# A change to a kernel

A Trainium2 kernel in raw Bass. Each change is traced through the code before it is run; then its result is given, and at the end why.

## The inputs

From the reference program:

~~~python
kernel_name = 'mk_xattn_ffn_d2_seqx_r4_a27e50'
~~~

The reference program's inputs, by name, type and shape:

~~~text
x: float32 [8, 256, 256]
ctx_1024: float32 [8, 256, 256]
mask_Bx1xSxS2_bf1: bool [8, 1, 256, 256]
L0_xattn_Wq: float32 [256, 256]
L0_xattn_bq: float32 [256]
L0_xattn_Wk: float32 [256, 256]
L0_xattn_bk: float32 [256]
L0_xattn_Wv: float32 [256, 256]
L0_xattn_bv: float32 [256]
L0_xattn_Wo: float32 [256, 256]
L0_xattn_bo: float32 [256]
L0_ffn_gate_w: float32 [256, 8]
L0_ffn_w1: float32 [8, 256, 1024]
L0_ffn_w2: float32 [8, 1024, 256]
L1_xattn_wq: float32 [256, 256]
L1_xattn_bq: float32 [256]
L1_xattn_wk: float32 [256, 256]
L1_xattn_bk: float32 [256]
L1_xattn_wv: float32 [256, 256]
L1_xattn_bv: float32 [256]
L1_xattn_wo: float32 [256, 256]
L1_xattn_bo: float32 [256]
L1_xattn_time_decay: float32 []
L1_ffn_wq: float32 [256, 256]
L1_ffn_bq: float32 [256]
L1_ffn_wk: float32 [256, 256]
L1_ffn_bk: float32 [256]
L1_ffn_wv: float32 [256, 256]
L1_ffn_bv: float32 [256]
L1_ffn_wo: float32 [256, 256]
L1_ffn_bo: float32 [256]
L1_ffn_ln1_g: float32 [256]
L1_ffn_ln1_b: float32 [256]
L1_ffn_ln2_g: float32 [256]
L1_ffn_ln2_b: float32 [256]
L1_ffn_wr: float32 [256, 8]
L1_ffn_w1: float32 [8, 256, 1024]
L1_ffn_b1: float32 [8, 1024]
L1_ffn_w2: float32 [8, 1024, 256]
L1_ffn_b2: float32 [8, 256]
~~~

## The kernel

This version passes the check below. Parts that the changes do not touch are left out, as marked.

~~~python
import concourse.bass as bass
from concourse import mybir
from contextlib import ExitStack
F32 = mybir.dt.float32
BF16 = mybir.dt.bfloat16
U8 = mybir.dt.uint8
U32 = mybir.dt.uint32
ALU = mybir.AluOpType
ACT = mybir.ActivationFunctionType
AX = mybir.AxisListType
P = 128
NB = 8
T = 256
C = 256
TT = T // P
CT = C // P
NH = 16
HD = C // NH
NE = 8
FF = 1024
FT = FF // P
CAP0 = 64
SLOT = 512
ST = SLOT // P
NT = NB * TT
# ... lines 26 to 31 stand in the diff
ROUTE_STEPS = PICK_STEPS + 5 + 6 + 4
# ... lines 33 to 35 left out
Q_TERM = [0, 0, 1, 0, 2, 1]
# ... lines 37 to 43 stand in the diff
NCF = _at
def wait(eng, sem, value):
    if isinstance(value, int) and value <= 0:
        return
    eng.wait_ge(sem, value)
def alone(eng):
    eng.nop(nofuse=True)
class Steps:
    def __init__(self, eng, sem, base):
        self.eng, self.sem, self.base, self.k = eng, sem, base, 0
    def step(self, ins, by=1):
        ins.then_inc(self.sem, by)
        self.k += by
    def settle(self):
        self.eng.wait_ge(self.sem, self.base + self.k)
class Turn:
    def __init__(self, m, par, phase=0):
        self.m, self.par, self.phase = m, par, phase
        self.n = 2 * m + par
    def next(self, k=1):
        q = self.par + k
        return Turn(self.m + q // 2, q % 2, self.phase)
    def batch(self, layer):
        return self.n - NB * layer
    def done(self, ahead):
        k = self.n + ahead
        if isinstance(k, int):
            k = min(max(k, NB * self.phase), NB if self.phase == 0 else 3 * NB)
        return k
# ... lines 73 to 103 left out
def routed(layer, n):
    return n if layer == 0 else n - NB
# ... lines 106 to 116 stand in the diff
            return ctx.enter_context(nc.sbuf_tensor(name, shape, dt))
        def sem(name):
            return ctx.enter_context(nc.semaphore(name))
        Xall = sb("Xall", [P, NT, C])
        XNall = sb("XNall", [P, NT, C])
        XINT = sb("XINT", [P, CT * NE * SLOT])
        YALL = sb("YALL", [P, NB * (NE // 2) * C])
        STK = sb("STK", [P, 2 * 2 * NH * T], BF16)
        WREG = sb("WREG", [P, 2 * (CT * FF + FT * C)])
# ... lines 126 to 128 left out
        QS = [stk[:, r, 0] for r in range(2)]
        KS = [stk[:, r, 1] for r in range(2)]
# ... lines 131 to 134 left out
        def carve(region, start, *shape, dt=F32):
            size = 1
            for s in shape:
                size *= s
            v = region[:, start:start + (size if dt == F32 else size // (2 if dt == BF16 else 4))]
            if dt != F32:
                v = v.bitcast(dt)
            names = "abcdef"[:len(shape)]
            if len(shape) > 1:
                kw = {names[i]: shape[i] for i in range(1, len(shape))}
                v = v.rearrange(f"p ({' '.join(names)}) -> p {' '.join(names)}", **kw)
            return v
        CTX = [carve(WREG, 512 * r, CT, T) for r in range(2)]
# ... lines 148 to 153 stand in the diff
        XRS = carve(WREG, 7168, TT, C)
        OQ = carve(WREG, 7680, 2, T)
        MASKU = [carve(YALL, 256 * r, 2, TT, T, dt=U8) for r in range(2)]
        BMK = [carve(YALL, 512 + 512 * r, 2, TT, T, dt=BF16) for r in range(2)]
        GSEL = [carve(YALL, 2048 * (1 + r), TT, NE, CAP0) for r in range(2)]
        XST = [carve(YALL, 6144 + 512 * r, TT, C) for r in range(2)]
# ... lines 160 to 166 stand in the diff
        CHOSEN = carve(YALL, 7680, T)[0:NB * NE]
        POS = carve(YALL, 7936, T)[0:NB * NE]
# ... lines 169 to 179 left out
        LOC = carve(XINT, 5376, 2, NT, NE)
# ... lines 181 to 194 stand in the diff
        ONES = sb("ONES", [P, P])
        POWH = sb("POWH", [P, TT])
        def cst(name):
# ... lines 198 to 207 stand in the diff
        NMT = sb("NMT", [NPART * NH, T], BF16)
# ... lines 209 to 225 left out
        PS = [ctx.enter_context(nc.psum_tensor(f"PS{i}", [P, 512], F32)) for i in range(2)]
        PTT = [ctx.enter_context(nc.psum_tensor(f"PTT{i}", [P, 2, 512], F32)) for i in range(2)]
        PO = ctx.enter_context(nc.psum_tensor("PO", [P, 512], F32))
        PM = ctx.enter_context(nc.psum_tensor("PM", [P, 512], F32))
        nm_bf = PO[:, :].bitcast(BF16)[0:NPART * NH, 2 * T:3 * T]
        s_const = sem("const_loaded")
        s_x0 = sem("x_first_loaded")
        s_x = sem("x_loaded")
        s_w = [sem(f"attn_weights_loaded{i}") for i in range(3)]
        s_ctx = [sem(f"ctx_loaded{r}") for r in range(2)]
        s_msk = [sem(f"mask_loaded{r}") for r in range(2)]
# ... lines 237 to 241 left out
        g_mask = sem("mask_converted")
        g_rstd = sem("rstd_ready")
        g_copy = sem("router_input_kept")
# ... lines 245 to 251 stand in the diff
        v_lnr = sem("router_norm_step")
        v_xn = sem("attn_input_ready")
        v_xr = sem("router_input_ready")
# ... lines 255 to 259 left out
        v_res = sem("residual_added")
        a_split = sem("parts_rounded")
        a_exp = sem("probs_ready")
        p_a = sem("projection_written")
        p_s = sem("scores_written")
# ... lines 265 to 267 left out
        p_wo = sem("attn_out_ready")
# ... lines 269 to 275 stand in the diff
        v_gsel = sem("gather_matrix_ready")
# ... lines 277 to 287 left out
        s_lnp = sem("norm_params_loaded")
# ... lines 289 to 295 left out
        v_out = sem("output_rows_ready")
        s_out = sem("output_stored")
        block = ctx.enter_context(nc.Block())
        def nln(layer, n):
            return 5 * n if layer < 2 else 13 * n - (13 - 5) * 2 * NB
        def nrt(k, layer):
            return 5 * k if layer == 0 else 7 * k - 2 * NB
        def expert_rounds(eng, first, step, layer):
            base = NE // 2 * layer
            first()
            step(base, 0, False)
# ... lines 307 to 317 left out
        def _(sp):
            def held(sem, value):
                wait(sp, sem, value)
                alone(sp)
# ... lines 322 to 327 stand in the diff
                r = layer % 2
                sp.dma_start(WQKV[r][:, :, :, :], wqkv[layer].rearrange("w (a p) c -> p w a c", p=P)).then_inc(s_w[layer], 16)
# ... lines 330 to 335 stand in the diff
                if lc is not None:
                    held(v_nmt, t.n + 1)
                    sp.dma_start(QS[t.par][KSTK:KSTK + NPART, :, :], NMT[:, :]).then_inc(s_nml[t.par], 16)
# ... lines 339 to 344 left out
                if lp == 1:
                    held(v_wct, z.n - NB)
                    b = z.batch(1)
                    for dst, src in ((BPOS, posd), (BPRB, prbd)):
                        v = src.rearrange("(b i h) t -> b h i t", b=NB, h=2)
                        for half in range(2):
                            sp.dma_start(dst[half * 64:half * 64 + 64, :, :], v[b, half].partition_broadcast(64)).then_inc(s_bc, 16)
                if lp == 1 and isinstance(z.n, int) and z.n == NB + 1:
# ... lines 353 to 359 stand in the diff
                        for dst, w, term in ((QS, 0, Q_TERM), (KS, 1, K_TERM)):
                            sp.dma_start(dst[q.par][j * HD:(j + 1) * HD, :, :], QKP[term[j]][:, w, :, :]).then_inc(s_stk[q.par], 16)
# ... lines 362 to 370 stand in the diff
            def load_expert(e, m, par, layer):
                held(p_y, ST * (2 * m + par - 1))
                sp.dma_start(W1[par], w1[layer, e].rearrange("(a p) f -> p a f", p=P)).then_inc(s_ew[par], 16)
                sp.dma_start(W2[par], w2[layer, e].rearrange("(f p) c -> p f c", p=P)).then_inc(s_ew[par], 16)
# ... lines 375 to 377 left out
            sp.dma_start(posd, POS).then_inc(s_rows, 16)
            sp.dma_start(prbd, PTK).then_inc(s_rows, 16)
            with sp.Fori(1, NE // 2) as m:
                load_expert(2 * m, m, 0, 0)
# ... lines 382 to 387 stand in the diff
            half = NE // 2
# ... lines 389 to 419 left out
        def _(pool):
            nc.gpsimd.memset(ONES[:, :], 1.0).then_inc(g_const, 1)
            nc.gpsimd.memset(POWH[:, :], -0.5).then_inc(g_const, 1)
            def rstd(sem_ve, value):
                pool.wait_ge(sem_ve, value)
                nc.gpsimd.tensor_tensor(RSTD[:, :], VE[:, :], POWH[:, :], ALU.pow).then_inc(g_rstd, 1)
            pool.wait_ge(g_const, 2)
# ... lines 427 to 450 stand in the diff
                    convert_mask(q, 1)
# ... lines 452 to 457 stand in the diff
                for i in range(NT):
                    nc.gpsimd.indirect_dma_start(
                        out=zbuf, out_offset=bass.IndirectOffsetOnAxis(ap=IDX[0][:, k, i:i + 1], axis=0),
                        in_=XNall[:, i, :], in_offset=None, bounds_check=NE * SLOT - 1, oob_is_err=False).then_inc(s_scat, 16)
# ... lines 462 to 470 left out
        def _(act):
            def body(t, lp, la, ls, lc, lo):
# ... lines 473 to 489 stand in the diff
                    act.wait_ge(p_a, 4 * q.n + 3)
# ... lines 491 to 548 left out
            def step(layer):
                def go(m, par, last):
                    q = Turn(m, par)
                    if not last:
                        hidden(q.next().m, q.next().par, layer)
                        if layer == 1 and not (isinstance(m, int) and m > NE // 2 and par == 0):
                            turned(q.next(2).m, q.next(2).par)
                return go
# ... lines 557 to 560 left out
            def first():
# ... lines 562 to 566 left out
        def _(dve):
# ... lines 568 to 571 left out
                c.step(nc.vector.memset(VA[r][:, :, :, :], 0.0))
# ... lines 573 to 579 stand in the diff
            c.settle()
# ... lines 581 to 586 left out
            c.step(nc.vector.tensor_scalar(TDP[:, 0:3], TDB[:, :], -1.0, None, ALU.mult))
# ... lines 588 to 595 stand in the diff
            def norm_begin(src, sem, base):
                s = Steps(dve, sem, base)
                alone(dve)
                for a in range(TT):
                    s.step(nc.vector.bn_stats(STATS[:, a, :], src(a)))
                s.settle()
                alone(dve)
                for a in range(TT):
                    s.step(nc.vector.bn_aggr(MV[:, a, :], STATS[:, a, :]))
# ... lines 605 to 622 stand in the diff
                    return (2 * t.n + 2, t.n + NB + 3, 3 * t.n - 19)[lo]
                p = t.done(3)
                return p + max(0, p - 2 * NB) + (min(max(t.n - 1, 0), NB) if t.phase == 0 else NB + max(0, t.n - 1 - 2 * NB))
            def body(t, lp, la, ls, lc, lo):
                lr = routes(lo)
                z, q, y = t.next(3), t.next(2), t.next(-1)
                r = None if la is None else la % 2
                before = t.done(2) + 16 * t.done(1)
                powers = powers_before(t, lo)
                first = isinstance(t.n, int)
# ... lines 633 to 651 left out
                def turn_group(g):
                    dve.wait_ge(p_pv, 8 * t.n + 2 * g + 2)
                    if g == 0:
                        wait(dve, v_ot, HEAD_STEPS * t.n)
                    elif g == 2:
                        dve.wait_ge(v_ot, HEAD_STEPS * t.n + 5)
                    nc.vector.transpose(OQ[:, g % 2, :], PO[:, 0:T]).then_inc(v_ot, 1)
# ... lines 659 to 672 stand in the diff
                    dve.wait_ge(p_nm, t.n + 1)
# ... lines 674 to 682 stand in the diff
                        nc.vector.tensor_tensor(xv, xv, pv, ALU.add).then_inc(v_res, 1)
# ... lines 684 to 702 stand in the diff
                    b = y.batch(lr)
                    dve.wait_ge(v_res, t.n)
                    src = Xall if lr == 0 else UALL
                    rows = lambda a: src[:, b * TT + a, :]
                    st = norm_begin(rows, v_lnr, nrt(k, lr))
                if lp == 1:
                    dve.wait_ge(s_bc, 64 * (z.n - NB + 1))
                    wait(dve, p_comb, z.n - NB - 1)
                    nc.vector.scalar_tensor_tensor(WCT[z.par].rearrange("p i t -> p (i t)"), BPOS.rearrange("p i t -> p (i t)"),
                                                   cst("slot"), BPRB.rearrange("p i t -> p (i t)"),
                                                   ALU.is_equal, ALU.mult).then_inc(v_wct, 1)
                scores(1)
                if lc is not None:
                    turn_group(0)
# ... lines 717 to 727 stand in the diff
                    normalise(t, 0)
                if lp == 1:
                    dve.wait_ge(p_comb, z.n - NB + 1)
                    xv = Xall[:, bass.ts(z.batch(1), TT), :]
# ... lines 732 to 759 stand in the diff
                    nc.vector.tensor_copy(LOG[:, bass.ts(b, TT), :],
                                          PM[:, 0:TT * NE].rearrange("p (a e) -> p a e", a=TT)).then_inc(v_log, 1)
# ... lines 762 to 769 stand in the diff
                    nc.vector.tensor_tensor(
# ... lines 771 to 821 left out
            def expert_out(layer):
                def go(m, par, last):
                    e = 2 * m + par
                    for st in range(ST):
                        bk = (PS[0], PS[1], PO, PM)[st]
# ... lines 827 to 837 left out
                return go
# ... lines 839 to 845 stand in the diff
            s = Steps(dve, v_rt, 0)
# ... lines 847 to 858 left out
                s.step(nc.vector.tensor_tensor(EQ, EQ, cst("rev").unsqueeze(1).to_broadcast([P, NT, NE]), ALU.mult))
# ... lines 860 to 918 left out
# ... lines 919 to 925 stand in the diff
                if w == 0:
                    pe.wait_ge(a_bank, 3 * q.n + 1)
                    src = XNT
                elif la < 2:
                    pe.wait_ge(s_ctx[q.par], 16 * (q.m + 1))
                    src = CTX[q.par]
                else:
                    src = XNT
                bk = PS[1 - w]
# ... lines 935 to 939 left out
            def values(q, la):
                kv = XNT if la == 2 else CTX[q.par]
                for tk in range(TT):
                    for a in range(CT):
# ... lines 944 to 964 stand in the diff
                    if k < 2 and projected is not None:
# ... lines 966 to 986 stand in the diff
                if pr % 2 == 0:
                    wait(pe, v_ot, HEAD_STEPS * t.n + (-3, 1, 2, 6)[pr // 2])
# ... lines 989 to 994 left out
            def body(t, lp, la, ls, lc, lo):
                lr = routes(lo)
                z, q, y = t.next(3), t.next(2), t.next(-1)
                before = t.done(2) + 16 * t.done(1)
# ... lines 999 to 1006 stand in the diff
# ... lines 1007 to 1018 left out
                if la is not None:
                    project(q, la, 1)
# ... lines 1021 to 1029 stand in the diff
                    shifted(t, lc, 0)
                    for pr in range(NH // 2):
# ... lines 1032 to 1038 stand in the diff
                        if pr == 3 and lr is not None:
                            router_turn(y, lr)
                        if pr == 5 and lr is not None:
                            router_logits(y, lr)
# ... lines 1043 to 1049 stand in the diff
                        router_turn(y, lr)
# ... lines 1051 to 1059 left out
                elif lr is not None:
# ... lines 1061 to 1067 stand in the diff
                        ins = nc.tensor.transpose(PM[:, ct * T + a * P:ct * T + (a + 1) * P], XRS[:, a, ct * P:(ct + 1) * P], ident)
# ... lines 1069 to 1140 left out
            def step(layer):
                def go(m, par, last):
                    q = Turn(m, par)
                    if not last:
                        hidden(q.next().m, q.next().par, layer)
                    for st in range(ST):
                        outputs(m, par, layer, st)
                        if st == 2 and layer == 1 and not last and not (isinstance(m, int) and m > NE // 2 and par == 0):
                            turn_inputs(q.next(2).m, q.next(2).par)
                return go
# ... lines 1151 to 1156 left out
            def first():
# ... lines 1158 to 1161 left out
def layout(inputs):
    import numpy as np
    a = {k: np.asarray(v) for k, v in inputs.items()}
# ... lines 1165 to 1181 stand in the diff
    p = np.arange(P)
    def put(name, value):
        cf[:, CF[name][0]:CF[name][1]] = value
# ... lines 1185 to 1187 left out
    put("slot", (p % CAP0)[:, None])
# ... lines 1189 to 1203 stand in the diff
        "w2": c(np.stack([a["L0_ffn_w2"], a["L1_ffn_w2"]])), "b2": c(a["L1_ffn_b2"]),
    }
def kernel(**inputs):
# ... lines 1207 to 1210 left out
    args = [nc.dram_tensor(f"in_{n}", v.shape, mybir.dt.from_np(v.dtype), kind="ExternalInput").ap() for n, v in arrays.items()]
    args.append(nc.dram_tensor("out_0", (NB, T, C), F32, kind="ExternalOutput").ap())
# ... lines 1213 to 1215 left out
~~~

## The check

Each version is built for the chip and then run in the instruction-level simulator with its race detector on. The run must end, and the outputs must be finite and agree with the reference within bounds. A version can fail by a data race, a semaphore race, a deadlock, NaN or inf, wrong values, a read of memory that it has not written, or a refusal by the build. The simulator fills memory that was never written with NaN and refuses most reads of bytes that still belong to an earlier tile.

## Change 1, to the kernel above

~~~diff
--- before.py
+++ after.py
@@ -26,6 +26,8 @@
 TERMS = 6
 KSTK = TERMS * HD
 NPART = 3
+KDEC = 2 * NPART
+PAIRS = NH // 8
 TOPK_STEPS = 6 + 2 * (CAP0 // 8) + 4
 PICK_STEPS = 5 + 5 + 6
 HEAD_STEPS = 2 * (2 + 3)
@@ -37,7 +39,7 @@
 K_TERM = [0, 1, 0, 2, 0, 1]
 CF = {}
 _at = 0
-for _name, _w in (("ident", P), ("tri", P), ("iota", CAP0), ("slot", 1), ("rev", NE), ("base", NE),
+for _name, _w in (("ident", P), ("tri", P), ("iota", CAP0), ("slot", 1), ("rev", NE), ("base", NE), ("part", NPART),
                   ("keep", 2 * NE * NT)):
     CF[_name] = (_at, _at + _w)
     _at += _w
@@ -106,11 +108,12 @@
 def routes(lo):
     return None if lo == 1 else lo
 def bass_two_layer_cross_attention_moe(
-    nc, x, ctxT, maskp, cf, cb, wqkv, wo, bqk, bv, gates, td, lnp, w1, b1, w2, b2, out,
+    nc, x, ctxT, maskp, cf, cb, cd, wqkv, wo, bo, bqk, bv, gates, td, lnp, w1, b1, w2, b2, out,
 ):
     posd = nc.dram_tensor("slot_of_token", [NB * NE, T], F32, kind="Internal").ap()
     prbd = nc.dram_tensor("prob_of_token", [NB * NE, T], F32, kind="Internal").ap()
     zbuf = nc.dram_tensor("expert_inputs", [NE * SLOT, C], F32, kind="Internal").ap()
+    decay_rows = nc.dram_tensor("decay_rows", [KDEC, 2, T], BF16, kind="Internal").ap()
     ybuf = nc.dram_tensor("expert_outputs", [NE * SLOT, C], F32, kind="Internal").ap()
     with ExitStack() as ctx:
         def sb(name, shape, dt=F32):
@@ -148,6 +151,8 @@
         BPOS = carve(WREG, 1024, NE // 2, T)
         BPRB = carve(WREG, 2048, NE // 2, T)
         WCT = [carve(WREG, 3072 + 1024 * r, NE // 2, T) for r in range(2)]
+        CD = carve(WREG, 3072, 2, 2, T, dt=BF16)
+        DROW = carve(WREG, 3584, 2, T, dt=BF16)
         XNT = carve(WREG, 5120, CT, T)
         QK32 = carve(WREG, 5632, 2, TT, T)
         XNS = carve(WREG, 6656, TT, C)
@@ -160,7 +165,9 @@
         LNP = carve(YALL, 0, 4, C)
         UALL = carve(XINT, 0, NT, C)
         PT = [carve(XINT, 4096 + 1024 * r, 2, TT, T) for r in range(2)]
-        OT = carve(XINT, 6144, 4, T)
+        OT = carve(XINT, 6144, PAIRS, T)
+        OC = carve(XINT, 6656, T // 32, 2, HD)
+        DECAY = carve(XINT, 7680, TT, T)
         XRT = carve(XINT, 7168, CT, T)
         PTK = carve(YALL, 7168, T)[0:NB * NE]
         WORK = carve(YALL, 7424, T)[0:NB * NE]
@@ -181,14 +188,15 @@
         TMP = carve(XINT, 5632, 2, NT, NE)
         GOT = [carve(XINT, 4096 * w, NT, C) for w in range(2)]
         WQKV = [sb(f"WQKV{r}", [P, 3, CT, C]) for r in range(2)]
-        WO = [sb(f"WO{r}", [P, 4, C]) for r in range(2)]
+        WO = [sb(f"WO{r}", [P, PAIRS, C]) for r in range(2)]
+        BO = [sb(f"BO{r}", [P, C]) for r in range(2)]
         BQK = [sb(f"BQK{r}", [P, 2, CT]) for r in range(2)]
         BQ4 = [sb(f"BQ4{r}", [P, CT]) for r in range(2)]
         BV = [sb(f"BV{r}", [P, C]) for r in range(2)]
         GATE = sb("GATE", [P, 2, CT, NE])
         TD = sb("TD", [P, 1])
         cfs = sb("cfs", [P, NCF])
-        cbs = sb("cbs", [P, P + TT * T], BF16)
+        cbs = sb("cbs", [P, P + TT * T + TT * P], BF16)
         TDI = sb("TDI", [P, NPART, P], BF16)
         TDP = sb("TDP", [P, NPART + 2])
         TDB = sb("TDB", [P, NPART], BF16)
@@ -198,10 +206,14 @@
             return cfs[:, CF[name][0]:CF[name][1]]
         ident, tri = cst("ident"), cst("tri")
         identb = cbs[:, 0:P]
-        dist = cbs[:, P:].rearrange("p (a t) -> p a t", a=TT)
+        dist = cbs[:, P:P + TT * T].rearrange("p (a t) -> p a t", a=TT)
+        corr = cbs[:, P + TT * T:].rearrange("p (a t) -> p a t", a=TT)
         QKP = [sb(f"QKP{i}", [P, 2, CT, T], BF16) for i in range(NPART)]
         VA = [sb(f"VA{r}", [P, TT, NH, 32]) for r in range(2)]
-        RS = sb("RS", [P, 2 * T // 32])
+        RS = sb("RS", [P, 2, T // 32])
+        JUNK = sb("JUNK", [P, TT, 2, T], BF16)
+        PSEL = sb("PSEL", [KDEC, 1])
+        TDP6 = sb("TDP6", [KDEC, NPART])
         MX = sb("MX", [P, TT, NH])
         NM = sb("NM", [P, 2, TT, NH])
         NMP = sb("NMP", [P, TT, NPART, NH], BF16)
@@ -245,7 +257,15 @@
         v_const = sem("dve_constants")
         v_bank = sem("score_bank_read_dve")
         a_bank = sem("score_bank_read_act")
-        v_split = sem("parts_subtracted")
+        g_split = sem("parts_subtracted")
+        g_aff = sem("scaled")
+        g_xn = sem("attn_input_scaled")
+        g_xr = sem("router_input_scaled")
+        g_bo = sem("output_bias_added")
+        g_base = sem("output_base_ready")
+        v_decay = sem("decay_rows_ready")
+        s_dec = sem("decay_rows_stored")
+        s_drow = sem("decay_rows_loaded")
         v_nm = sem("negmax_step")
         v_nmt = sem("negmax_rows_ready")
         v_lnp = sem("prep_norm_step")
@@ -269,7 +289,6 @@
         p_rt = sem("router_input_turned")
         p_log = sem("logits_ready")
         p_comb = sem("combine_ready")
-        v_base = sem("output_base_ready")
         v_topk = sem("topk_step")
         a_topk = sem("router_exp_ready")
         p_topk = sem("topk_turned")
@@ -322,6 +341,7 @@
             sp.dma_start(Xall[:, 0:TT, :], x[0].rearrange("(a p) c -> p a c", p=P)).then_inc(s_x0, 16)
             sp.dma_start(cfs[:, :], cf).then_inc(s_const, 16)
             sp.dma_start(cbs[:, :], cb.bitcast(BF16)).then_inc(s_const, 16)
+            sp.dma_start(CD[0:KDEC], cd.bitcast(BF16)).then_inc(s_const, 16)
             sp.dma_start(TD[:, :], td.partition_broadcast(P)).then_inc(s_const, 16)
             sp.dma_start(GATE[:, :, :, :], gates.rearrange("l (a p) e -> p l a e", p=P)).then_inc(s_const, 16)
             def load_attn(layer):
@@ -330,6 +350,7 @@
                 sp.dma_start(BQK[r][:, :, :], bqk[layer]).then_inc(s_w[layer], 16)
                 sp.dma_start(BV[r][:, :], bv[layer].partition_broadcast(P)).then_inc(s_w[layer], 16)
                 sp.dma_start(WO[r][:, :, :], wo[layer]).then_inc(s_w[layer], 16)
+                sp.dma_start(BO[r][:, :], bo[layer].partition_broadcast(P)).then_inc(s_w[layer], 16)
             load_attn(0)
             def body(t, lp, la, ls, lc, lo):
                 z, q = t.next(3), t.next(2)
@@ -353,7 +374,7 @@
                     held(p_comb, 1)
                     sp.dma_start(LNP, lnp.partition_broadcast(P)).then_inc(s_lnp, 16)
                 if la is not None:
-                    held(v_split, 2 * (q.n + 1))
+                    held(g_split, 2 * (q.n + 1))
                     held(a_split, 2 * (q.n + 1))
                     held(p_st, 8 * (q.n - 1))
                     for j in range(TERMS):
@@ -362,9 +383,12 @@
             load_attn(1)
             for i in range(1, NB):
                 sp.dma_start(Xall[:, TT * i:TT * i + TT, :], x[i].rearrange("(a p) c -> p a c", p=P)).then_inc(s_x, 16)
+            held(v_decay, 1)
+            sp.dma_start(decay_rows, DROW[0:KDEC]).then_inc(s_dec, 16)
             attention_rounds_0(sp, body)
             sp.dma_start(zbuf.rearrange("(p k) c -> p k c", p=P), ZERO[:, :].unsqueeze(1).to_broadcast([P, NE * SLOT // P, C])).then_inc(s_zero, 16)
             held(p_wo, NB)
+            held(g_bo, NB)
             load_attn(2)
             held(g_copy, NB + 1)
             held(p_log, NB)
@@ -382,6 +406,11 @@
                 load_expert(2 * m + 1, m, 1, 0)
             held(s_rows, 32)
             held(p_y, ST * NE)
+            held(s_dec, 16)
+            for r in range(2):
+                for w, dst in ((0, QS), (1, KS)):
+                    sp.dma_start(dst[r][KSTK + NPART:KSTK + NPART + KDEC, :, :],
+                                 decay_rows[:, w].unsqueeze(1).to_broadcast([KDEC, NH, T])).then_inc(s_drow, 16)
             attention_rounds_12(sp, body)
             held(g_copy, 2 * NB + 1)
             held(p_log, 2 * NB)
@@ -427,24 +456,65 @@
             nc.gpsimd.memset(XNall[:, 0, 0:1], 0.0).then_inc(g_copy, 1)
             def convert_mask(q, which):
                 nc.gpsimd.tensor_scalar(BMK[q.par][:, which], MASKU[q.par][:, which], 1.0, BIG, ALU.subtract, ALU.mult).then_inc(g_mask, 1)
+            def affine(x, rows, before, done, count):
+                for i, op, sem in ((0, ALU.mult, g_aff), (1, ALU.add, done)):
+                    par = LNP[:, rows + i, :].unsqueeze(1).to_broadcast([P, TT, C])
+                    if i == 0:
+                        pool.wait_ge(*before)
+                    else:
+                        pool.wait_ge(g_aff, count + 1)
+                    nc.gpsimd.tensor_tensor(x, x, par, op).then_inc(sem, 1)
+            def affines_before(t):
+                if isinstance(t.n, int):
+                    return t.done(3) - 2 * NB + max(0, t.done(-1) - 2 * NB)
+                return 2 * t.n + 2 - 4 * NB
+            def add_output_bias(z, lp):
+                if isinstance(z.n, int) and z.n % NB == 0:
+                    pool.wait_ge(s_w[lp], 80)
+                if lp == 2:
+                    pool.wait_ge(v_xn, z.n + 1)
+                v = (UALL if lp == 2 else Xall)[:, bass.ts(z.batch(lp), TT), :]
+                if lp < 2:
+                    pool.wait_ge(v_xn, z.n + 1)
+                nc.gpsimd.tensor_tensor(v, v, BO[lp % 2][:, :].unsqueeze(1).to_broadcast([P, TT, C]), ALU.add).then_inc(g_bo, 1)
             def body(t, lp, la, ls, lc, lo):
                 lr = routes(lo)
-                z, q = t.next(3), t.next(2)
-                if la == 0:
-                    pool.wait_ge(s_msk[q.par], 16 * (q.m + 1))
-                    wait(pool, p_s, 16 * (q.n - 1))
-                    alone(pool)
-                    convert_mask(q, 0)
-                if lr is not None:
-                    y = t.next(-1)
-                    k = routed(lr, y.n)
-                    rstd(v_lnr, nrt(k, lr) + 5)
-                    pool.wait_ge(v_xr, k + 1)
-                    nc.gpsimd.tensor_copy(XNall[:, bass.ts(y.batch(lr), TT), :], XRS).then_inc(g_copy, 1)
-                if lp is not None:
+                z, q, y = t.next(3), t.next(2), t.next(-1)
+                aff = affines_before(t)
+                if lp in (0, 2):
                     rstd(v_lnp, nln(lp, z.n) + 5)
                     if lp == 2:
                         rstd(v_lnp, nln(lp, z.n) + 11)
+                        affine(XNS, 0, (v_xn, z.n + 1), g_xn, aff)
+                        aff = aff + 1
+                    add_output_bias(z, lp)
+                if la == 0:
+                    pool.wait_ge(s_msk[q.par], 16 * (q.m + 1))
+                    wait(pool, v_bank, t.done(2) + 16 * t.done(1))
+                    alone(pool)
+                    convert_mask(q, 0)
+                if la is not None:
+                    pool.wait_ge(a_split, 2 * q.n + 1)
+                    nc.gpsimd.tensor_tensor(QK32, QK32, QKP[0][:, :, :, :], ALU.subtract).then_inc(g_split, 1)
+                if lr is not None:
+                    k = routed(lr, y.n)
+                    rstd(v_lnr, nrt(k, lr) + 5)
+                if la is not None:
+                    pool.wait_ge(a_split, 2 * q.n + 2)
+                    nc.gpsimd.tensor_tensor(QKP[2][:, :, :, :], QK32, QKP[1][:, :, :, :], ALU.subtract).then_inc(g_split, 1)
+                if lr is not None:
+                    if lr == 2:
+                        affine(XRS, 2, (v_xr, k + 1), g_xr, aff)
+                        pool.wait_ge(g_xr, k + 1 - NB)
+                    else:
+                        pool.wait_ge(v_xr, k + 1)
+                    nc.gpsimd.tensor_copy(XNall[:, bass.ts(y.batch(lr), TT), :], XRS).then_inc(g_copy, 1)
+                if lo == 2:
+                    xv = Xall[:, bass.ts(y.batch(2), TT), :]
+                    nc.gpsimd.tensor_tensor(xv, xv, UALL[:, bass.ts(y.batch(2), TT), :], ALU.add).then_inc(g_base, 1)
+                if lp == 1:
+                    rstd(v_lnp, nln(lp, z.n) + 5)
+                    add_output_bias(z, lp)
                 if la == 0:
                     wait(pool, p_st, 8 * (q.n - 1))
                     alone(pool)
@@ -452,6 +522,7 @@
             attention_rounds_0(pool, body)
             attention_rounds_12(pool, body)
             pool.wait_ge(s_zero, 16)
+            pool.wait_ge(g_base, NB)
             pool.wait_ge(v_rt, ROUTE_STEPS)
             pool.wait_ge(g_copy, 2 * NB + 1)
             for k in range(2):
@@ -473,17 +544,17 @@
                 lr = routes(lo)
                 q = t.next(2)
                 def middle_parts():
-                    act.wait_ge(v_split, 2 * q.n + 1)
+                    act.wait_ge(g_split, 2 * q.n + 1)
                     nc.scalar.copy(QKP[1][:, :, :, :], QK32).then_inc(a_split, 1)
                 if la is not None:
                     r = la % 2
                     if isinstance(q.n, int) and q.n % NB == 0:
-                        act.wait_ge(v_const, 16 + q.n // NB)
-                        act.wait_ge(s_w[la], 64)
+                        act.wait_ge(v_const, 18 + q.n // NB)
+                        act.wait_ge(s_w[la], 80)
                     act.wait_ge(p_a, 4 * q.n + 1)
                     nc.scalar.copy(XNT.rearrange("p a t -> p (a t)"), PS[0][:, :]).then_inc(a_bank, 1)
                     act.wait_ge(p_a, 4 * q.n + 2)
-                    wait(act, v_split, 2 * q.n)
+                    wait(act, g_split, 2 * q.n)
                     for c in range(CT):
                         ins = nc.scalar.activation(QK32[:, 0, c, :], PS[1][:, c * T:(c + 1) * T], ACT.Identity, bias=BQ4[r][:, c:c + 1], scale=0.25)
                     ins.then_inc(a_bank, 1)
@@ -573,7 +644,7 @@
             c.settle()
             for r in range(2):
                 c.step(nc.vector.memset(VA[r][:, :, :, 0:1], 1.0))
-            dve.wait_ge(s_const, 64)
+            dve.wait_ge(s_const, 80)
             c.step(nc.vector.tensor_copy(TDB[:, 0:1], TD[:, :]))
             c.settle()
             c.step(nc.vector.tensor_tensor(TDP[:, 3:4], TD[:, :], TDB[:, 0:1], ALU.subtract))
@@ -588,8 +659,14 @@
             c.settle()
             for i in range(NPART):
                 c.step(nc.vector.tensor_scalar(TDI[:, i, :], identb, TDP[:, i:i + 1], None, ALU.mult))
+            part = CF["part"][0]
+            c.step(nc.vector.tensor_tensor(TDP6[:, :], TDP[0:KDEC, 0:NPART], cfs[0:KDEC, part:part + NPART], ALU.mult))
+            c.settle()
+            c.step(nc.vector.tensor_reduce(PSEL[:, :], TDP6[:, :], AX.X, ALU.add))
+            c.settle()
+            nc.vector.scalar_tensor_tensor(DROW[0:KDEC], CD[0:KDEC, 0], PSEL[:, :], CD[0:KDEC, 1], ALU.mult, ALU.add).then_inc(v_decay, 1)
             def quarter_bias(layer):
-                dve.wait_ge(s_w[layer], 64)
+                dve.wait_ge(s_w[layer], 80)
                 c.step(nc.vector.tensor_scalar(BQ4[layer % 2][:, :], BQK[layer % 2][:, 0, :], 0.25, None, ALU.mult))
                 c.settle()
             quarter_bias(0)
@@ -605,18 +682,14 @@
                 s.settle()
                 s.step(nc.vector.tensor_scalar(VE[:, :], MV[:, :, 1], EPS, None, ALU.add))
                 return s
-            def norm_end(dst, src, s, powers, done, affine):
+            def norm_end(dst, src, s, powers, done):
                 dve.wait_ge(g_rstd, powers)
                 for a in range(TT):
                     ins = nc.vector.tensor_scalar(dst[:, a, :], src(a), MV[:, a, 0:1], RSTD[:, a:a + 1], ALU.subtract, ALU.mult)
-                if affine is not None or done is None:
+                if done is None:
                     s.step(ins)
                     s.settle()
-                if affine is not None:
-                    s.step(nc.vector.tensor_tensor(dst, dst, LNP[:, affine, :].unsqueeze(1).to_broadcast([P, TT, C]), ALU.mult))
-                    s.settle()
-                    ins = nc.vector.tensor_tensor(dst, dst, LNP[:, affine + 1, :].unsqueeze(1).to_broadcast([P, TT, C]), ALU.add)
-                if done is not None:
+                else:
                     ins.then_inc(done, 1)
             def powers_before(t, lo):
                 if not isinstance(t.n, int):
@@ -659,14 +732,15 @@
                 def normalise(u, pair):
                     s = Steps(dve, v_ot, HEAD_STEPS * u.n + 5 * pair + 2)
                     s.settle()
-                    blocks = OQ.rearrange("p i (b d) -> p (i b) d", d=32)
-                    s.step(nc.vector.reciprocal(RS[:, :], blocks[:, :, 0]))
+                    blocks = OQ.rearrange("p i (b d) -> p i b d", d=32)
+                    s.step(nc.vector.reciprocal(RS[:, :, :], blocks[:, :, :, 0]))
                     s.settle()
-                    s.step(nc.vector.tensor_tensor(blocks, blocks, RS[:, :].unsqueeze(2).to_broadcast([P, 2 * T // 32, 32]), ALU.mult))
+                    s.step(nc.vector.tensor_tensor(OC.rearrange("p b i d -> p i b d"), blocks[:, :, :, 1:1 + HD],
+                                                   RS[:, :, :].unsqueeze(3).to_broadcast([P, 2, T // 32, HD]), ALU.mult))
                     s.settle()
                     if pair == 0:
                         wait(dve, p_wo, u.n)
-                    s.step(nc.vector.transpose(OT[:, 2 * pair:2 * pair + 2, :].rearrange("p i t -> p (i t)"), OQ.rearrange("p i t -> p (i t)")))
+                    s.step(nc.vector.transpose(OT[:, pair, :], OC.rearrange("p b i d -> p (b i d)")))
                 if lo is not None:
                     normalise(y, 1)
                 if lc is not None:
@@ -674,9 +748,31 @@
                     if not (first and t.n == 0):
                         dve.wait_ge(s_nml[y.par], 16 * (y.m + 1))
                     nc.vector.tensor_copy(NMT[:, :], nm_bf).then_inc(v_nmt, 1)
+                def prepared_rows(a):
+                    return Xall[:, z.batch(lp) * TT + a, :]
+                if lp in (0, 2):
+                    if lp == 0:
+                        dve.wait_ge(s_x0 if first and z.n == 0 else s_x, 16 if first and z.n == 0 else 112)
+                    else:
+                        dve.wait_ge(v_res, z.n - NB + 1)
+                        if first and z.n == 2 * NB:
+                            dve.wait_ge(s_lnp, 16)
+                    st = norm_begin(prepared_rows, v_lnp, nln(lp, z.n))
+                    if lp == 0:
+                        wait(dve, p_a, 4 * (z.n - 1) + 1)
+                        norm_end(XNS, prepared_rows, st, powers + 1, v_xn)
+                        powers = powers + 1
+                    else:
+                        norm_end(UALL[:, bass.ts(z.batch(lp), TT), :], prepared_rows, st, powers + 1, None)
+                        urows = lambda a: UALL[:, z.batch(lp) * TT + a, :]
+                        st = norm_begin(urows, v_lnp, nln(lp, z.n) + 6)
+                        dve.wait_ge(p_a, 4 * (z.n - 1) + 1)
+                        norm_end(XNS, urows, st, powers + 2, v_xn)
+                        powers = powers + 2
                 if lo is not None:
                     b = y.batch(lo)
                     dve.wait_ge(p_wo, t.n)
+                    dve.wait_ge(g_bo, t.n)
                     xv = Xall[:, bass.ts(b, TT), :]
                     pv = PM[:, :].rearrange("p (a c) -> p a c", a=TT)
                     if lo < 2:
@@ -684,19 +780,25 @@
                     else:
                         uv = UALL[:, bass.ts(b, TT), :]
                         nc.vector.tensor_tensor(uv, uv, pv, ALU.add).then_inc(v_res, 1)
-                        dve.wait_ge(v_res, t.n)
-                        nc.vector.tensor_tensor(xv, xv, uv, ALU.add).then_inc(v_base, 1)
-                if la is not None:
-                    dve.wait_ge(a_split, 2 * q.n + 1)
-                    nc.vector.tensor_tensor(QK32, QK32, QKP[0][:, :, :, :], ALU.subtract).then_inc(v_split, 1)
                 def scores(hp):
                     if ls is None:
                         return
+                    if hp == 0 and ls == 0:
+                        dve.wait_ge(g_mask, 2 * t.next().n + 1)
                     for a in range(TT):
                         k = 2 * hp + a
                         dve.wait_ge(p_s, 16 * t.next().n + k + 1)
-                        nc.vector.tensor_reduce(MX[:, a, 2 * hp:2 * hp + 2],
-                                                PS[(k + 1) % 2][:, :].rearrange("p (h k) -> p h k", h=2), AX.X, ALU.max).then_inc(v_bank, 1)
+                        bank = PS[(k + 1) % 2][:, :].rearrange("p (h k) -> p h k", h=2)
+                        if ls == 2:
+                            ins = nc.vector.tensor_reduce(MX[:, a, 2 * hp:2 * hp + 2], bank, AX.X, ALU.max)
+                        else:
+                            wait(dve, v_bank, before + max(k - 1, 0))
+                            alone(dve)
+                            for h in range(2):
+                                ins = nc.vector.tensor_tensor_reduce(
+                                    out=JUNK[:, a, h], in0=bank[:, h, :], in1=BMK[t.next().par][:, 0, a, :] if ls == 0 else DECAY[:, a, :],
+                                    scale=1.0, scalar=-3e38, op0=ALU.add, op1=ALU.max, accum_out=MX[:, a, 2 * hp + h:2 * hp + h + 1])
+                        ins.then_inc(v_bank, 1)
                 scores(0)
                 if lr is not None:
                     k = routed(lr, y.n)
@@ -717,11 +819,8 @@
                 if lr is not None:
                     dve.wait_ge(g_copy, k + 1)
                     powers = powers + 1
-                    norm_end(XRS, rows, st, powers, v_xr, 2 if lr == 2 else None)
+                    norm_end(XRS, rows, st, powers, v_xr)
                 scores(2)
-                if la is not None:
-                    dve.wait_ge(a_split, 2 * q.n + 2)
-                    nc.vector.tensor_tensor(QKP[2][:, :, :, :], QK32, QKP[1][:, :, :, :], ALU.subtract).then_inc(v_split, 1)
                 scores(3)
                 if lc is not None:
                     turn_group(1)
@@ -732,28 +831,14 @@
                     nc.vector.tensor_tensor(xv, xv, PM[:, :].rearrange("p (a c) -> p a c", a=TT), ALU.add).then_inc(v_comb, 1)
                     dve.wait_ge(v_comb, z.n - NB + 1)
                 scores(4)
-                if lp is not None:
-                    zb = z.batch(lp)
-                    if lp == 0:
-                        dve.wait_ge(s_x0 if first and z.n == 0 else s_x, 16 if first and z.n == 0 else 112)
-                    if lp == 2:
-                        dve.wait_ge(v_res, z.n - NB + 1)
-                        if first and z.n == 2 * NB:
-                            dve.wait_ge(s_lnp, 16)
-                    zrows = lambda a: Xall[:, zb * TT + a, :]
-                    st = norm_begin(zrows, v_lnp, nln(lp, z.n))
+                if lp == 1:
+                    st = norm_begin(prepared_rows, v_lnp, nln(lp, z.n))
                 scores(5)
                 if lc is not None:
                     turn_group(2)
-                if lp is not None:
-                    wait(dve, p_a, 4 * (z.n - 1) + 1)
-                    powers = powers + 1
-                    if lp < 2:
-                        norm_end(XNS, zrows, st, powers, v_xn, None)
-                    else:
-                        norm_end(UALL[:, bass.ts(zb, TT), :], zrows, st, powers, None, None)
-                        urows = lambda a: UALL[:, zb * TT + a, :]
-                        st = norm_begin(urows, v_lnp, nln(lp, z.n) + 6)
+                if lp == 1:
+                    dve.wait_ge(p_a, 4 * (z.n - 1) + 1)
+                    norm_end(XNS, prepared_rows, st, powers + 1, v_xn)
                 scores(6)
                 if lr is not None:
                     dve.wait_ge(p_log, k + 1)
@@ -762,8 +847,6 @@
                 scores(7)
                 if lc is not None:
                     turn_group(3)
-                if lp == 2:
-                    norm_end(XNS, urows, st, powers + 1, v_xn, 0)
                 if la is not None:
                     dve.wait_ge(p_a, 4 * q.n + 4)
                     wait(dve, p_pv, 8 * (q.n - 1))
@@ -839,7 +922,9 @@
             dve.wait_ge(s_rows, 32)
             expert_rounds(dve, lambda: None, expert_out(0), 0)
             for r in range(2):
-                nc.vector.memset(KS[r][KSTK:KSTK + 32, :, :], 1.0)
+                nc.vector.memset(KS[r][KSTK:KSTK + NPART, :, :], 1.0)
+            nc.vector.tensor_scalar(DECAY, dist, TD[:, :], -1.0, ALU.mult, ALU.mult).then_inc(v_decay, 1)
+            dve.wait_ge(v_decay, 2)
             attention_rounds_12(dve, body)
             dve.wait_ge(v_log, 2 * NB)
             dve.wait_ge(p_wo, 3 * NB)
@@ -919,7 +1004,7 @@
         @block.tensor
         def _(pe):
             mm = nc.tensor.matmul
-            pe.wait_ge(s_const, 64)
+            pe.wait_ge(s_const, 80)
             pe.wait_ge(v_const, 15)
             def project(q, la, w):
                 r = la % 2
@@ -944,21 +1029,9 @@
                         ins = mm(PS[1][:, tk * C:(tk + 1) * C], kv[:, a, tk * P:(tk + 1) * P], WQKV[la % 2][:, 2, a, :],
                                  start=(a == 0), stop=(a == CT - 1))
                 ins.then_inc(p_a, 1)
-            def bias(outv, layer, par, which, tile):
-                if which == 0:
-                    rhs = (BMK[par][:, 0, tile, :] if layer == 0 else dist[:, tile, :]).unsqueeze(1).to_broadcast([P, 2, T])
-                else:
-                    rhs = BMK[par][:, 1] if layer == 0 else dist
-                if layer == 0:
-                    mm(outv, identb, rhs, start=True, stop=True, skip_group_check=True)
-                elif layer == 1:
-                    for i in range(NPART):
-                        mm(outv, TDI[:, i, :], rhs, start=(i == 0), stop=True, skip_group_check=True)
-            def scores(q, la, hp, before, projected):
+            def scores(q, hp, before, projected):
                 if hp == 0:
                     pe.wait_ge(s_stk[q.par], 192 * (q.m + 1))
-                    if la == 0:
-                        pe.wait_ge(g_mask, 2 * q.n + 1)
                 for a in range(TT):
                     k = 2 * hp + a
                     bk = PS[(k + 1) % 2]
@@ -966,21 +1039,29 @@
                         pe.wait_ge(a_bank, projected + 2 + k)
                     else:
                         pe.wait_ge(v_bank, before + max(k - 1, 0))
-                    bias(bk[:, :].rearrange("p (h k) -> p h k", h=2), la, q.par, 0, a)
                     for h in range(2):
                         ins = mm(bk[:, h * T:(h + 1) * T], QS[q.par][0:KSTK, 2 * hp + h, a * P:(a + 1) * P],
-                                 KS[q.par][0:KSTK, 2 * hp + h, :], start=(la == 2), stop=True, skip_group_check=True)
+                                 KS[q.par][0:KSTK, 2 * hp + h, :], start=True, stop=True)
                     ins.then_inc(p_s, 1)
             def shifted(t, lc, pr):
                 if pr == 0 and lc == 0:
                     pe.wait_ge(g_mask, 2 * (t.n + 1))
+                if pr == 0 and lc == 1 and isinstance(t.n, int):
+                    pe.wait_ge(s_drow, 64)
+                rows = KSTK + NPART + (KDEC if lc == 1 else 0)
                 wait(pe, a_exp, 8 * t.n + pr - 1)
                 for h in range(2):
-                    bk = PTT[pr % 2][:, h, :].rearrange("p (a t) -> p a t", a=TT)
-                    bias(bk, lc, t.par, 1, None)
+                    flat = PTT[pr % 2][:, h, :]
+                    bk = flat.rearrange("p (a t) -> p a t", a=TT)
+                    if lc == 0:
+                        mm(bk, identb, BMK[t.par][:, 1], start=True, stop=True, skip_group_check=True)
                     for a in range(TT):
-                        ins = mm(bk[:, a, :], KS[t.par][0:KSTK + NPART, 2 * pr + h, a * P:(a + 1) * P],
-                                 QS[t.par][0:KSTK + NPART, 2 * pr + h, :], start=(lc == 2), stop=True, skip_group_check=True)
+                        ins = mm(bk[:, a, :], KS[t.par][0:rows, 2 * pr + h, a * P:(a + 1) * P],
+                                 QS[t.par][0:rows, 2 * pr + h, :], start=(lc != 0), stop=True, skip_group_check=True)
+                    if lc == 1:
+                        for i in range(NPART):
+                            ins = mm(flat.rearrange("p (x t) -> p x t", t=P)[:, 0:4:3, :], TDI[:, i, :], corr,
+                                     start=False, stop=True, skip_group_check=True)
                 ins.then_inc(p_st, 1)
             def weigh(t, pr):
                 pe.wait_ge(a_exp, 8 * t.n + pr + 1)
@@ -999,8 +1080,11 @@
                 projected = None if la is None else 3 * q.n
                 if la is not None:
                     if isinstance(q.n, int) and q.n % NB == 0 and q.n < 2 * NB:
-                        pe.wait_ge(s_w[la], 64)
-                    pe.wait_ge(v_xn, q.n + 1)
+                        pe.wait_ge(s_w[la], 80)
+                    if la == 2:
+                        pe.wait_ge(g_xn, q.n - 2 * NB + 1)
+                    else:
+                        pe.wait_ge(v_xn, q.n + 1)
                     wait(pe, v_bank, before)
                     wait(pe, a_bank, projected)
                     alone(pe)
@@ -1021,9 +1105,9 @@
                 if lo is not None:
                     pe.wait_ge(v_ot, HEAD_STEPS * t.n)
                     for a in range(TT):
-                        for i in range(4):
+                        for i in range(PAIRS):
                             ins = mm(PM[:, a * C:(a + 1) * C], OT[:, i, a * P:(a + 1) * P], WO[lo % 2][:, i, :],
-                                     start=(i == 0), stop=(i == 3))
+                                     start=(i == 0), stop=(i == PAIRS - 1))
                     ins.then_inc(p_wo, 1)
                 if lc is not None:
                     pe.wait_ge(s_nml[t.par], 16 * (t.m + 1))
@@ -1032,7 +1116,7 @@
                         if pr + 1 < NH // 2:
                             shifted(t, lc, pr + 1)
                         if ls is not None:
-                            scores(t.next(), ls, pr, before, projected)
+                            scores(t.next(), pr, before, projected)
                         weigh(t, pr)
                         if pr == 2 and lp == 1:
                             combine(z, t, lo)
@@ -1043,7 +1127,7 @@
                 else:
                     for hp in range(8):
                         if ls is not None:
-                            scores(t.next(), ls, hp, before, projected)
+                            scores(t.next(), hp, before, projected)
                         if hp == 2 and lp == 1:
                             combine(z, t, lo)
                     if lr is not None:
@@ -1061,7 +1145,10 @@
                     pe.wait_ge(v_log, routed(lr, y.n) + 1)
             def router_turn(z, layer):
                 k = routed(layer, z.n)
-                pe.wait_ge(v_xr, k + 1)
+                if layer == 2:
+                    pe.wait_ge(g_xr, k + 1 - NB)
+                else:
+                    pe.wait_ge(v_xr, k + 1)
                 pe.wait_ge(v_res, z.n + 1)
                 for ct in range(CT):
                     for a in range(TT):
@@ -1165,17 +1252,15 @@
     f32 = np.float32
     def heads(w):
         return w.reshape(*w.shape[:-1], NH // 2, CT, HD).swapaxes(-3, -2).swapaxes(-2, -1).reshape(w.shape)
-    w3, wo, bqk, bv = [], [], [], []
+    w3, wo, bos, bqk, bv = [], [], [], [], []
     for wq, wk, wv, w_o, bq, bk, b_v, bo in (
         [a[f"L0_xattn_{n}"] for n in ("Wq", "Wk", "Wv", "Wo", "bq", "bk", "bv", "bo")],
         [a[f"L1_xattn_{n}"].T for n in ("wq", "wk", "wv", "wo", "bq", "bk", "bv", "bo")],
         [a[f"L1_ffn_{n}"] for n in ("wq", "wk", "wv", "wo", "bq", "bk", "bv", "bo")],
     ):
         w3.append(np.stack([heads(wq), heads(wk), wv]))
-        rows = np.zeros((4, 4, 32, C), f32)
-        rows[:, :, 1:1 + HD] = w_o.reshape(4, 4, HD, C)
-        rows[0, 0, 0] = bo
-        wo.append(rows.reshape(4, P, C).swapaxes(0, 1))
+        wo.append(w_o.reshape(PAIRS, 2, 4, HD, C).transpose(2, 1, 3, 0, 4).reshape(P, PAIRS, C))
+        bos.append(bo)
         bqk.append(np.stack([heads(bq).reshape(CT, P), heads(bk).reshape(CT, P)]).transpose(2, 0, 1))
         bv.append(b_v)
     cf = np.zeros((P, NCF), f32)
@@ -1189,15 +1274,26 @@
     put("rev", NE - np.arange(NE)[None, :])
     put("base", SLOT * np.arange(NE)[None, :])
     put("keep", (np.arange(2 * NE * NT) % NT != 0)[None, :])
+    put("part", p[:, None] % NPART == np.arange(NPART)[None, :])
+    place = np.arange(T) - P
+    s = np.where(place < 0, -1, 1)
+    cd = np.zeros((KDEC, 2, 2, T), f32)
+    cd[:NPART, 1, 0] = s * place
+    cd[:NPART, 0, 1] = 1
+    cd[NPART:, 0, 0] = -s
+    cd[NPART:, 1, 1] = place
+    d = np.arange(P)[None, :] - np.arange(P)[:, None]
+    corr = np.concatenate([abs(d) + d, abs(d) - d], 1)
     k = np.arange(T)
     dist = np.abs((k[:, None] - k[None, :]).reshape(TT, P, T)).transpose(1, 0, 2).reshape(P, TT * T)
-    cb = (np.concatenate([np.eye(P), dist], 1).astype(f32).view(np.uint32) >> 16).astype(np.uint16)
+    bf16 = lambda v: (v.astype(f32).view(np.uint32) >> 16).astype(np.uint16)
+    cb = bf16(np.concatenate([np.eye(P), dist, corr], 1))
     mask = a["mask_Bx1xSxS2_bf1"].reshape(NB, T, T)
     mask = np.stack([mask, mask.swapaxes(1, 2)], 1).view(np.uint8)
     c = np.ascontiguousarray
     return {
-        "x": c(a["x"]), "ctxT": c(a["ctx_1024"].swapaxes(1, 2)), "maskp": c(mask), "cf": cf, "cb": cb,
-        "wqkv": c(np.stack(w3)), "wo": c(np.stack(wo)), "bqk": c(np.stack(bqk)), "bv": c(np.stack(bv)),
+        "x": c(a["x"]), "ctxT": c(a["ctx_1024"].swapaxes(1, 2)), "maskp": c(mask), "cf": cf, "cb": cb, "cd": bf16(cd),
+        "wqkv": c(np.stack(w3)), "wo": c(np.stack(wo)), "bo": c(np.stack(bos)), "bqk": c(np.stack(bqk)), "bv": c(np.stack(bv)),
         "gates": c(np.stack([a["L0_ffn_gate_w"], a["L1_ffn_wr"]])), "td": c(a["L1_xattn_time_decay"].reshape(1)),
         "lnp": c(np.stack([a[f"L1_ffn_ln{i}_{n}"] for i in (1, 2) for n in "gb"])),
         "w1": c(np.stack([a["L0_ffn_w1"], a["L1_ffn_w1"]])), "b1": c(a["L1_ffn_b1"].reshape(NE, FT, P).swapaxes(1, 2)),
~~~

### Trace

1. Hunks in order.
- Constants: KDEC=6, PAIRS=2. CF gains "part".
- Arguments cd and bo are added, and DRAM tensor decay_rows.
- CD and DROW are carved in WREG. OT shrinks, and OC and DECAY are added in XINT.
- WO shrinks. BO, JUNK, PSEL and TDP6 are new, cbs is wider, and RS is reshaped.
- Semaphores: g_split replaces v_split and g_base replaces v_base. New are g_aff, g_xn, g_xr, g_bo, v_decay, s_dec and s_drow.
- SP: CD and BO loads, a decay_rows store, and loads into QS/KS rows 99 to 104.
- Pool: the affines, output bias, splits and base add move here.
- ACT: wait values change.
- DVE: decay constants, norm_end without affine, a compact normalise, early norms for lp 0 and 2, and tensor_tensor_reduce in scores.
- PE: bias matmuls are dropped from scores, decay rows and corr go into shifted, and WO runs over 2 pairs.
- layout: new wo, bo, cd and corr packing.

2. Carves. In floats, CD takes 2·2·256/2 = 512, so 3072..3584, and DROW takes 3584..3840. OT is 6144..6656, OC is 8·2·16 = 256 so 6656..6912, XRT is 7168..7680, and DECAY is 7680..8192. XINT holds 2·8·512 = 8192. Nothing printed overlaps inside the attention phase.

3. Constant counts. SP issues cfs, cbs, CD, TD and GATE on s_const, which is 5·16 = 80, and DVE and PE wait for 80. load_attn has five DMAs after the change, so s_w reaches 80. Two extra `c.step` calls (TDP6, PSEL) turn 16 into 18 for `act.wait_ge(v_const, 18 + q.n // NB)`. PE's 15 still covers TDI, which comes before the two new steps. These agree.

4. Is the decay algebra right? Rows 0..2 give s·(q-128)·(-td) and rows 3..5 give -s·(-td)·(k-128), so their sum is -td·s·(q-k). Off the diagonal tiles s(q-k) = |q-k|. On tile 0 the missing part is |d|+d, and on tile 1 it is |d|-d, with d = q-k. `[:, 0:4:3, :]` selects blocks 0 and 3, the two diagonal blocks. The values are at most 254 and even, so bf16 holds them exactly. `start=False` follows a start=True matmul for each column range. The second start clears the bank's bits, yet block a=0 is already complete; the later corr matmul on block 0 would then meet clear bits. By the Trainium skill's page on PSUM, `first_mm` clears the whole 2 KiB bank, not just the output's columns. In PTT each h is one bank of 512 floats, and a=0 and a=1 both use `start=(lc != 0)`, so for lc=1 block x=0 has its bit cleared by the a=1 matmul. The correction then overwrites block 0 instead of adding. That gives wrong values for layer 1, if the run gets far enough to compare them.

5. JUNK and MX in scores. Step k waits `v_bank, before + max(k - 1, 0)`, so step k-2, the last user of JUNK[:, a], has completed. For k=0 and k=1, before covers the last turn's 16. The operands are one PSUM and one SBUF input. BMK for t+1 is guarded by `g_mask, 2*t.next().n + 1`. Pool's overwrite of BMK waits for v_bank at done(2)+16·done(1), after the scores of t. The reads are ordered.

6. DROW's reader. `sp.dma_start(decay_rows, DROW[0:KDEC])` increments s_dec, and `held(s_dec, 16)` stands after the layer 0 expert loads. WREG has 2·(2048+2048) = 8192 floats, all of it expert weights, so a W1 or W2 load covers 3584..3840. The printed lines show no completion wait for the store before that load. The Trainium skill's DMA page says that one queue does not order completion across engines. The store is issued a whole attention phase earlier, so the overlap is remote in time. Whether it is reported rests on how the detector treats one queue; some lines before the loads are also left out.

7. Pool base add. `pool.wait_ge(g_base, NB)` precedes the scatter, so the final output path follows it. UALL is read after the `v_lnr` wait, which follows DVE's own `dve.wait_ge(v_res, t.n)`. Ordered.

8. Output bias. g_bo reaches z+1 after v_xn. DVE's residual for y = t-1 waits `g_bo, t.n`, which is y+1. load_attn(2) waits for g_bo NB before it overwrites BO[0]. Ordered as well.

9. Do the norm step counts still match their bases? norm_begin makes 2 bn_stats, 2 bn_aggr and 1 VE, so 5 steps. The old layer 2 preparation made 5, then 1 (done None), then 5, then 1 plus 1 in the affine branch: 13. The new one makes 5, 1 and 5, and its last norm_end takes the else branch, `ins.then_inc(done, 1)`, which adds nothing to v_lnp. The new total is 11. The function nln, which no hunk touches, still returns `13 * n - (13 - 5) * 2 * NB`. The hunk offsets either side of it (269 to 289, one line removed there, then 322 to 341) both give 19, so nothing changed between them.

10. Run it by hand. z.n=16: the base is 208-128 = 80, and v_lnp really is 16·5 = 80. The first settle waits for 82 and gets it. The second norm_begin has base 86, and Pool waits for 85 and 91. At the end v_lnp is 91. z.n=17: the base is 221-128 = 93. DVE issues two bn_stats, so v_lnp reaches 93, and `self.eng.wait_ge(self.sem, self.base + self.k)` waits for 95. Only DVE's own later steps raise v_lnp, so DVE stops for ever. Pool waits for 98 and PE starves.

11. nrt has the same fault: layer 2 returns `7 * k - 2 * NB`, yet the router norm now makes only 5 steps. k=8 gives 40, which is right; k=9 gives 47 against 45. It would stop DVE later than step 10 does.

12. Weighing. The v_lnp stall at z.n=17 (t.n=14) is certain on every schedule, and it stops the run before any output can be compared. The overwritten decay correction of step 4 would therefore never be seen at the output. The DROW reuse is earlier but depends on the detector's view of one queue, so it ranks second. The forecast is a hang in the third attention layer, with DVE waiting for 95 while v_lnp stands at 93.

Verdict before the run: it deadlocks (chance of passing: 2 in 100).

### Result

The version deadlocked.

~~~text
DeadlockException: Deadlock detected!
simulate(): machine quiescent with 53 timeline(s) still parked — deadlock:
  core 0 I-10492: parked on SemWait { wait: SyncWait { sync_type: semaphore, id: 121, ant_name: Some("score_bank_read_dve"), wait_mode: sem_ge_imm, wait_value: Some(257), wait_reg: None }, receive_overhead_ns: 29 }
  core 0 I-1276: parked on SemWait { wait: SyncWait { sync_type: semaphore, id: 134, ant_name: Some("prep_norm_step"), wait_mode: sem_ge_imm, wait_value: Some(98), wait_reg: None }, receive_overhead_ns: 35 }
~~~

## Trying a fix

Steps 9 to 11 found the fault. The message's 98 on prep_norm_step is Pool's `rstd` wait at z.n=17: base 93 plus 5. The 257 on score_bank_read_dve is the tensor engine's k=2 wait at t.n=14, starved by DVE. Steps 4 and 6 are mended too.

~~~diff
--- before.py
+++ after.py
@@ -317,7 +317,7 @@
         block = ctx.enter_context(nc.Block())
         def nln(layer, n):
-            return 5 * n if layer < 2 else 13 * n - (13 - 5) * 2 * NB
+            return 5 * n if layer < 2 else 11 * n - (11 - 5) * 2 * NB
         def nrt(k, layer):
-            return 5 * k if layer == 0 else 7 * k - 2 * NB
+            return 5 * k
         def expert_rounds(eng, first, step, layer):
             base = NE // 2 * layer
@@ -390,4 +390,5 @@
             held(p_wo, NB)
             held(g_bo, NB)
+            held(s_dec, 16)
             load_attn(2)
             held(g_copy, NB + 1)
@@ -407,5 +408,4 @@
             held(s_rows, 32)
             held(p_y, ST * NE)
-            held(s_dec, 16)
             for r in range(2):
                 for w, dst in ((0, QS), (1, KS)):
@@ -1059,8 +1059,8 @@
                         ins = mm(bk[:, a, :], KS[t.par][0:rows, 2 * pr + h, a * P:(a + 1) * P],
                                  QS[t.par][0:rows, 2 * pr + h, :], start=(lc != 0), stop=True, skip_group_check=True)
-                    if lc == 1:
-                        for i in range(NPART):
-                            ins = mm(flat.rearrange("p (x t) -> p x t", t=P)[:, 0:4:3, :], TDI[:, i, :], corr,
-                                     start=False, stop=True, skip_group_check=True)
+                        if lc == 1:
+                            for i in range(NPART):
+                                ins = mm(bk[:, a, a * P:(a + 1) * P], TDI[:, i, :], corr[:, a, :],
+                                         start=False, stop=True, skip_group_check=True)
                 ins.then_inc(p_st, 1)
             def weigh(t, pr):
~~~

With 11 per preparation the bases run 80, 91, 102, and with `5 * k` the router bases run 40, 45, which match the steps made. Each correction now follows its own tile's first write, before the other tile clears the bank's bits, and DROW is stored before expert weights arrive. The remaining risk is a race or wrong value in layer 2 or the final routing, which the hang hid; left-out lines there may still matter. Chance of passing: 77 in 100.

The patched version passed the check.

The pass confirms that the patch cures the stall; it was not run on a chip. The router base, tile order and moved `held(s_dec, 16)` were not tested alone. The forecast that DROW is stored before expert weights arrive rests on left-out lines. Given up: one correction matmul per part over both diagonal blocks; now each tile has its own. A `start` set for layer 1 only at `a == 0` would also do.

## Why change 1 failed

A settle compares the semaphore with base plus steps made since, so the base must equal the steps of all earlier calls. Before the change, the affine branch supplied the two steps by which 13 exceeds 11, and 7 exceeds 5.

The fault of step 4 came with the change too: before it, layer 1's first bias matmul covered the whole bank and set its written-bits, and every later one accumulated.

By the code the awaited value is never produced, so a chip would hang too.

The trace in hindsight. The forecast was right, by the right cause: steps 9 and 10 decided it.

Step 2 is false in "Nothing printed overlaps": `WCT[0]` takes 3072..4096 of WREG, over both `CD` and `DROW`. `WCT` is first written when lp is 1, after `held(s_dec, 16)`. Step 12's "the third attention layer" holds only for the preparation that stops: t.n=14 itself is batch 6 of the second layer, while the third is being prepared.

Step 4's fault is real by the PSUM page, but the deadlock hid it, and no run shows it alone. The same holds for step 11. Step 6 rests partly on left-out lines; the failing run reported no race there before it stopped, and the patched version moves the wait, so neither run settles it for a chip.

To carry over. When a change adds or removes counted steps in a helper whose semaphore base is computed by a separate formula, recount the steps per call and compare base and true count beyond the first changed call, since the base of that call counts only earlier steps and may still agree.
